# A change to a kernel

A Trainium2 kernel in raw Bass. Each change is traced through the code before it is run; then its result is given, and at the end why.

## The inputs

The reference program's inputs, by name, type and shape:

~~~text
x: float32 [32, 256, 256]
cond_1024: float32 [32, 256]
ctx_1024: float32 [32, 256, 256]
L0_xcond_W_mod: float32 [256, 1536]
L0_xcond_b_mod: float32 [1536]
L0_xcond_W_qkv: float32 [256, 768]
L0_xcond_b_qkv: float32 [768]
L0_xcond_W_proj: float32 [256, 256]
L0_xcond_b_proj: float32 [256]
L0_xcond_W_qc: float32 [256, 256]
L0_xcond_b_qc: float32 [256]
L0_xcond_W_kvc: float32 [256, 512]
L0_xcond_b_kvc: float32 [512]
L0_xcond_W_cproj: float32 [256, 256]
L0_xcond_b_cproj: float32 [256]
L0_xcond_W_mlp1: float32 [256, 1024]
L0_xcond_b_mlp1: float32 [1024]
L0_xcond_W_mlp2: float32 [1024, 256]
L0_xcond_b_mlp2: float32 [256]
~~~

## The kernel

This version passes the check below. Parts that the changes do not touch are left out, as marked.

~~~python
from contextlib import ExitStack
import concourse.bass as bass
from concourse import mybir
F32 = mybir.dt.float32
F16 = mybir.dt.float16
ALU = mybir.AluOpType
ACT = mybir.ActivationFunctionType
AX_X = mybir.AxisListType.X
P = 128
LN_EPS = 1e-6
TILES = 16
SHIFT_UNIT = 64.0
PLAN = {
    "max_self": (0, 0, 0), "exp_self": (0, 1, 6), "max_cross": (2, 1, 0), "exp_cross": (3, 0, 6),
    "load_x": (-2, 1, 13), "ln1": (-1, 0, 0), "norm1": (-1, 0, 6), "t1": (-1, 0, 8), "t1_hi": (-1, 0, 9),
    "t1_lo": (-1, 0, 10), "q": (-1, 0, 14), "q_hi": (-1, 0, 15), "q_lo": (-1, 0, 15), "stack_q": (-1, 1, 5),
    "k": (-1, 1, 2), "k_hi": (-1, 1, 2), "k_lo": (-1, 1, 6), "stack_k": (-1, 1, 6), "v": (-1, 1, 11),
    "v_hi": (-1, 1, 11), "split_self": (0, 0, 15), "m_self": (0, 1, 1), "m_copy_self": (0, 1, 2),
    "o_gather_self": (1, 0, 11), "o_recip_self": (1, 0, 12), "r_out_self": (1, 0, 15), "r_back_self": (1, 1, 1),
    "o_norm_self": (1, 1, 1), "o_hi_self": (1, 1, 3), "o_lo_self": (1, 1, 4), "rows_a": (0, 1, 1),
    "xr": (0, 1, 13), "proj": (1, 1, 6), "x2": (1, 1, 9), "x2_add": (1, 1, 12), "ln2": (1, 1, 13),
    "norm2": (2, 0, 1), "t2": (2, 0, 2), "t2_hi": (2, 0, 2), "t2_lo": (2, 0, 3), "qc": (2, 0, 5),
# ... lines 23 to 35 left out
BANK = {
# ... lines 37 to 39 left out
AHEAD = {
# ... lines 41 to 61 left out
PE_ORDER = ("m_self", "m_cross", "qc", "cproj", "tc", "kc", "t3", "mlp1_0", "mlp1_1", "mlp1_2", "mlp1_3", "vc", "t1",
            "proj", "mlp2", "q", "k", "v", "t2")
AV_AFTER = 6
class Batch:
    def __init__(self, n):
        self.n, self.pair, self.u = n, n // 2, n % 2
def moment(step, n):
    lag, half, slot = PLAN[step]
    return ((n + lag) * 2 + half) * TILES + slot - AHEAD.get(n, {}).get(step, 0)
# ... lines 71 to 86 left out
        def predecessors(turns):
            turns = [t[1:] for t in sorted(turns)]
            return dict(zip(turns[1:], turns))
# ... lines 90 to 93 left out
        for bank in set(BANK.values()):
# ... lines 95 to 98 left out
        self.last = max(max(at for _, at in self.steps), max(self.av))
def block_kernel(nc, x, cond, ctx_in, W_mod, b_mod, W_qkv, b_qkv, W_proj, b_proj, W_qc, b_qc, W_kvc, b_kvc,
                 W_cproj, b_cproj, W_mlp1, b_mlp1, W_mlp2, b_mlp2, out):
    NB, T, D = x.shape
    F = W_mlp1.shape[1]
    C, FC = D // P, F // P
    NH = 16
    HD = D // NH
    assert (NB, T, D, HD, C, FC) == (32, 256, 256, 16, 2, 8)
    PAIRS = NH // 2
    KINDS = ("self", "cross")
    line = Timeline(NB, KINDS)
    def slots(at, late_setup, last_setup=None):
        for slot in range(line.first, line.last + 1):
            if slot == 0:
                late_setup()
            if slot == 2 * TILES and last_setup:
                last_setup()
            at(slot, lambda step: line.steps.get((step, slot)))
    with ExitStack() as stack:
        def sb(name, shape, dt=F32):
            return stack.enter_context(nc.sbuf_tensor(name, shape, dt))
        def psum(name, banks):
            return stack.enter_context(nc.psum_tensor(name, [P, banks, 512], F32))
        def sem(name):
            return stack.enter_context(nc.semaphore(name))
        def sems(name):
            return [sem(f"{name}_{u}") for u in range(2)]
        max_ps, exp_ps, o_ps, dense_ps = psum("max_ps", 2), psum("exp_ps", 2), psum("o_ps", 1), psum("dense_ps", 3)
# ... lines 128 to 141 left out
        X = sb("X", [P, 2, 2, D])
        Ctx = sb("Ctx", [P, 2, D])
        XR = sb("XR", [P, 2, D])
        X2 = sb("X2", [P, 2, 2, D])
        XC = sb("XC", [P, 2, 2, D])
        X3 = sb("X3", [P, 2, D])
        Y = sb("Y", [P, 2, D])
        LN = ("1", "2", "c", "3")
# ... lines 150 to 157 left out
        rows_b = sb("rows_b", [P, 2, 2, D])
# ... lines 159 to 161 left out
        V = {k: sb(f"V_{k}", [P, 2, 2, NH, 2 * HD]) for k in KINDS}
# ... lines 163 to 167 left out
        o_sb = {k: sb(f"o_sb_{k}", [P, 2, C * T]) for k in KINDS}
        o_n = {k: sb(f"o_n_{k}", [P, C, T]) for k in KINDS}
        o_d = {k: sb(f"o_d_{k}", [P, 32]) for k in KINDS}
        o_r = {k: sb(f"o_r_{k}", [P, 32]) for k in KINDS}
        o_rb = {k: sb(f"o_rb_{k}", [P, C, T]) for k in KINDS}
        ot = {k: sb(f"ot_{k}", [P, 2, C, T], F16) for k in KINDS}
        G = sb("G", [P, FC, T])
        g_split = sb("g_split", [P, 2, FC, T], F16)
        def dram(name, shape, dt=F32):
            return nc.dram_tensor(name, shape, dt, kind="Internal").ap()
# ... lines 178 to 180 left out
        ready = {n: sem(f"ready_{n}") for n in BANK}
        taken = {n: sem(f"taken_{n}") for n in BANK}
        max_ready = {k: sem(f"max_ready_{k}") for k in KINDS}
        max_taken = {k: sem(f"max_taken_{k}") for k in KINDS}
# ... lines 185 to 188 left out
        o_copied = {k: sem(f"o_copied_{k}") for k in KINDS}
        o_recip = {k: sem(f"o_recip_{k}") for k in KINDS}
        o_mult = {k: sem(f"o_mult_{k}") for k in KINDS}
        ot_hi, ot_lo = ({k: sem(f"{n}_{k}") for k in KINDS} for n in ("ot_hi", "ot_lo"))
        stats_done, mv_done = ({k: sem(f"{n}_{k}") for k in LN} for n in ("stats", "mv"))
        norm_step = {k: sem(f"norm_step_{k}") for k in LN}
        hi_done = {n: sem(f"hi_{n}") for n in ("t1", "t2", "tc", "t3", "q", "k", "qc", "kc")}
        g_hi, g_lo = sem("g_hi"), sem("g_lo")
        xr_done, xc_done, xm_done = sem("xr_done"), sem("xc_done"), sem("xm_done")
        x2_done, y_done = sem("x2_done"), sem("y_done")
        x_in, c_in, stored = sems("x_in"), sems("c_in"), sems("stored")
        rows_a_in, rows_b_in = sems("rows_a_in"), sems("rows_b_in")
        stacked = {n: sems(f"stacked_{n}") for n in split}
        mrow_in = {k: sems(f"mrow_{k}") for k in KINDS}
        o_n_in, o_d_in, r_out, o_rb_in = (
            {k: sems(f"{n}_{k}") for k in KINDS} for n in ("o_n_in", "o_d_in", "r_out", "o_rb_in"))
        bias_in = sem("bias_in")
        setup_in, w_in = sem("setup_in"), [sem(f"w_in_{i}") for i in range(4)]
        w_hi_done, w_lo_done, late_in = sem("w_hi_done"), sem("w_lo_done"), sem("late_in")
        zeroed, ident_zero, ident_made, consts = sem("zeroed"), sem("ident_zero"), sem("ident_made"), sem("consts")
        pe_set, dve_set, act_set, sp_set = sem("pe_set"), sem("dve_set"), sem("act_set"), sem("sp_set")
        QKV_OF = {"q": "self", "k": "self", "qc": "cross", "kc": "cross"}
        STACK_DMAS = {"q": 6, "k": 6, "qc": 6, "kc": 6}
        PART = 3 * HD
        def dmas(b, n):
            return (b.pair + 1) * (16 * n)
        def wait_dmas_before(eng, pair_of_sems, b, n):
            if b.n == 0:
                return
            eng.wait_ge(pair_of_sems[1 - b.u], dmas(Batch(b.n - 1), n))
        def wait_count(eng, s, value):
            if value > 0:
                eng.wait_ge(s, value)
        def flat(t):
            return t[:].rearrange("p a b -> p (a b)")
# ... lines 224 to 227 left out
        W_ORDER = ("qkv", "mlp1", "kvc", "proj", "qc", "cproj", "mlp2")
        EARLY_W = W_ORDER[:-1]
        w_wait = {"qkv": (0, 16), "mlp1": (1, 16), "kvc": (2, 64), "proj": (2, 64), "qc": (2, 64), "cproj": (2, 64),
                  "mlp2": (3, 16)}
        STACKED_COLS = {"qkv": [(0, HD ** -0.5), (D, 1.0)], "qc": [(0, HD ** -0.5)], "kvc": [(0, 1.0)]}
        PLAIN_COLS = {"qkv": slice(2 * D, 3 * D), "qc": None, "kvc": slice(D, 2 * D)}
        def w_parts(name, w):
            parts = []
            for at, scale in STACKED_COLS.get(name, []):
                src = staged[name][:, :, at:at + D].rearrange("p k (g c a d) -> p k c a d g", g=4, c=C, a=2)
                dst = w[:, :, at:at + D].rearrange("p k (c a d g) -> p k c a d g", c=C, a=2, g=4)
                parts += [(src[:, k, c, a], dst[:, k, c, a], scale) for k in range(C) for c in range(C) for a in range(2)]
            cols = PLAIN_COLS.get(name, slice(0, w_shapes[name][1]))
            if cols is not None:
                parts.append((staged[name][:, :, cols], w[:, :, cols], 1.0))
            return parts
        def stacked_bias(src, at, a, c):
            return bass.AP(tensor=src.tensor, offset=at + 16 * a + 32 * c, ap=[[1, HD], [64, 4], [1, 1]])
        room = q_stack["cross"][:].rearrange("p u a b -> p (u a b)").bitcast(F32)
        MOD = room[0:NB, 0:6 * D]
# ... lines 248 to 264 left out
        def three(eng, dst, a_hi, a_lo, b_hi, b_lo, first=True, last=True):
            eng.matmul(dst, a_hi, b_hi, start=first, stop=False)
            eng.matmul(dst, a_hi, b_lo, start=False, stop=False)
            return eng.matmul(dst, a_lo, b_hi, start=False, stop=last)
# ... lines 269 to 271 left out
        def _(sp):
# ... lines 273 to 283 left out
            def load_weight(name):
                nc.sync.dma_start(staged[name], w_dram[name].rearrange("(k p) n -> p k n", p=P)
                                  ).then_inc(w_in[w_wait[name][0]], 16)
# ... lines 287 to 300 left out
            def late_setup():
                sp.wait_ge(dve_set, 12)
                nc.sync.dma_start(rows_a_dram[:, 0], MOD[:, 2 * D:3 * D]).then_inc(sp_set, 16)
                nc.sync.dma_start(rows_b_dram[:, 0], MOD[:, 5 * D:6 * D]).then_inc(sp_set, 16)
                nc.sync.dma_start(rows_a_dram[:, 1], gb_a).then_inc(sp_set, 16)
                nc.sync.dma_start(rows_b_dram[:, 1], gb_m).then_inc(sp_set, 16)
                nc.sync.dma_start(bc_dram, bc_row[0:1]).then_inc(sp_set, 16)
                sp.wait_ge(sp_set, 16 * 5)
                nc.sync.dma_start(bc_rows[:], bass.AP(tensor=bc_dram.tensor, offset=0, ap=[[0, P], [1, D]])).then_inc(sp_set, 16)
            def sp_wait(s, value):
                if value > 0:
                    sp.wait_ge(s, value)
            def load_x(b):
                sp_wait(xr_done, b.n - 1)
                sp_wait(norm_step["1"], (b.n - 1) * 3)
                nc.sync.dma_start(X[:, b.u], x[b.n:b.n + 1].rearrange("a (t p) d -> p (a t) d", p=P)
                                  ).then_inc(x_in[b.u], 16)
            def load_c(b):
                sp_wait(norm_step["c"], b.n * 3)
                nc.sync.dma_start(Ctx[:], ctx_in[b.n:b.n + 1].rearrange("a (t p) d -> p (a t) d", p=P)
                                  ).then_inc(c_in[b.u], 16)
            def load_rows(b, dst, src, s):
                row = src[b.n:b.n + 1].rearrange("a r d -> a (r d)")
                nc.sync.dma_start(dst[:, b.u].rearrange("p r d -> p (r d)"), row.to_broadcast([P, 2 * D])
                                  ).then_inc(s[b.u], 16)
            def do_stack(b, n):
                kind = QKV_OF[n]
                if kind == "cross" and b.n == 0:
                    sp.wait_ge(consts, 3)
                sp_wait(exp_ready[kind], (b.n - 1) * TILES)
                for sign, parts in ((1, (1, 2) if n[0] == "q" else (0, 1)), (0, (0,) if n[0] == "q" else (2,))):
                    sp_wait(hi_done[n] if sign else taken[n], b.n + 1)
                    stack_of = (q_stack if n[0] == "q" else k_stack)[kind]
                    for part in parts:
                        for ab in range(2):
                            at = 64 * ab + HD * part
                            nc.sync.dma_start(stack_of[at:at + HD, b.u], split[n][64 * ab:64 * ab + 64, sign]
                                              ).then_inc(stacked[n][b.u], 16)
            def mrow(b, kind):
                sp_wait(taken[f"m_{kind}"], b.n + 1)
                for ab in range(2):
                    nc.sync.dma_start(q_stack[kind][64 * ab + PART:64 * ab + PART + 2, b.u],
                                      mt[kind][16 * ab:16 * ab + 16]).then_inc(mrow_in[kind][b.u], 16)
            def o_gather(b, kind):
                sp_wait(o_recip[kind], b.n)
                sp_wait(o_copied[kind], b.n * 4 + 4)
                nc.sync.dma_start(o_d[kind][:], o_sb[kind][1:P:32].rearrange("p g (a e) -> p (g a) e", e=32)
                                  ).then_inc(o_d_in[kind][b.u], 16)
                sp_wait(ot_lo[kind], b.n)
                for g in range(2):
                    nc.sync.dma_start(o_n[kind][64 * g:64 * g + 64], o_sb[kind][0:P:2, g]
                                      ).then_inc(o_n_in[kind][b.u], 16)
            def r_store(b, kind):
                sp_wait(o_recip[kind], b.n + 1)
                flat = r_dram[kind][b.u].rearrange("j g (a e) -> (j g a) e", e=32)
                nc.sync.dma_start(flat, o_r[kind][:]).then_inc(r_out[kind][b.u], 16)
            def r_fetch(b, kind):
                sp_wait(r_out[kind][b.u], dmas(b, 1))
                sp_wait(o_mult[kind], b.n)
                for g in range(2):
                    rows = r_dram[kind][b.u, :, g]
                    (j_step, j_n), (e_step, e_n) = [tuple(v) for v in rows.ap]
                    nc.sync.dma_start(o_rb[kind][64 * g:64 * g + 64],
                                      bass.AP(tensor=rows.tensor, offset=rows.offset,
                                              ap=[[j_step, j_n], [0, HD], [e_step, e_n]])).then_inc(o_rb_in[kind][b.u], 16)
            def store(b):
                sp_wait(y_done, b.n + 1)
                nc.sync.dma_start(out[b.n:b.n + 1].rearrange("a (t p) d -> p (a t) d", p=P), Y[:]
                                  ).then_inc(stored[b.u], 16)
            def at(slot, due):
                if (b := due("load_x")):
                    load_x(b)
                if (b := due("rows_a")):
                    sp_wait(taken["proj"], b.n - 1)
                    load_rows(b, rows_a, rows_a_dram, rows_a_in)
                if (b := due("rows_b")):
                    sp_wait(taken["mlp2"], b.n - 1)
                    load_rows(b, rows_b, rows_b_dram, rows_b_in)
                if (b := due("load_c")):
                    load_c(b)
                for kind in KINDS:
                    if (b := due(f"m_copy_{kind}")):
                        mrow(b, kind)
                for n in split:
                    if (b := due(f"stack_{n}")):
                        do_stack(b, n)
                for kind in KINDS:
                    if (b := due(f"o_gather_{kind}")):
                        o_gather(b, kind)
                    if (b := due(f"r_out_{kind}")):
                        r_store(b, kind)
                    if (b := due(f"r_back_{kind}")):
                        r_fetch(b, kind)
                if (b := due("store")):
                    store(b)
            slots(at, late_setup)
            for u in range(2):
                sp.wait_ge(stored[u], 16 * NB // 2)
        @block.tensor
        def _(pe):
            pe.wait_ge(ident_made, 1)
            pe.wait_ge(dve_set, 1)
            for c in range(C):
                mm = pe.transpose(dense_ps[:, 0, c * NB:(c + 1) * NB], csil[:, c * P:(c + 1) * P], ident[0:NB, 0:NB])
            mm.then_inc(pe_set, 1)
            pe.wait_ge(dve_set, 2)
            for i in range(3):
                dst = (max_ps, max_ps, exp_ps)[i][0:NB, i % 2]
                for c in range(C):
                    mm = pe.matmul(dst, cT[:, c], (wm, wm2)[c][:, i * 512:(i + 1) * 512], start=c == 0, stop=c == C - 1)
            mm.then_inc(pe_set, 1)
            pe.wait_ge(dve_set, 3)
            for i, part in enumerate((0, 1, 3, 4)):
                for c in range(C):
                    mm = pe.transpose(dense_ps[:, 1, (2 * i + c) * NB:(2 * i + c + 1) * NB],
                                      MOD[:, part * D + c * P:part * D + (c + 1) * P], ident[0:NB, 0:NB])
            mm.then_inc(pe_set, 1)
            pe.wait_ge(dve_set, 5)
            pe.wait_ge(w_lo_done, 1)
# ... lines 420 to 453 left out
            def last_setup():
                pe.wait_ge(consts, 2)
            def tenant(b, unit):
                if (prev := line.tenant_before.get((unit, b.n))):
                    pe.wait_ge(taken[prev[0]], prev[1] + 1)
                return dense_ps[:, BANK[unit]]
            def turn(b, unit, k):
                pe.wait_ge(norm_step[k], b.n * 3 + 3)
                ps = tenant(b, unit)
                for c in range(C):
                    for t in range(2):
                        mm = pe.transpose(ps[:, c * T + t * P:c * T + (t + 1) * P], xn[k][:, t, c * P:(c + 1) * P], ident[:])
                mm.then_inc(ready[unit], 1)
            def features_out(b, unit, src, name, col):
                ps = tenant(b, unit)
                for m in range(2):
                    for c in range(C):
                        w = slice(col + m * P, col + (m + 1) * P)
                        mm = three(pe, ps[:, m * T:(m + 1) * T], w_hi[name][:, c, w], w_lo[name][:, c, w],
                                   src[:, 0, c], src[:, 1, c], c == 0, c == C - 1)
                mm.then_inc(ready[unit], 1)
            def tokens_out(b, unit, src, name, col):
                ps = tenant(b, unit)
                for t in range(2):
                    tok = slice(t * P, (t + 1) * P)
                    for c in range(C):
                        mm = three(pe, ps[:, t * D:(t + 1) * D], src[:, 0, c, tok], src[:, 1, c, tok],
                                   w_hi[name][:, c, col:col + D], w_lo[name][:, c, col:col + D], c == 0, c == C - 1)
                mm.then_inc(ready[unit], 1)
            def turn_maxima(b, kind):
                pe.wait_ge(mh_step[kind], b.n * 2 + 2)
                ps = tenant(b, f"m_{kind}")
                for qt in range(2):
                    mm = pe.transpose(ps[:, 0:P].bitcast(F16)[:, qt * P:(qt + 1) * P],
                                      mh_wide[kind][:, 32 * qt:32 * qt + P], ident16[:])
                mm.then_inc(ready[f"m_{kind}"], 1)
            def mlp2_part(b, part):
                t, half = part // 2, part % 2
                if part == 0:
                    pe.wait_ge(g_lo, b.n * 4 + 4)
                    tenant(b, "mlp2")
                ps = dense_ps[:, BANK["mlp2"]]
                tok = slice(t * P, (t + 1) * P)
                for f in range(half * FC // 2, (half + 1) * FC // 2):
                    mm = three(pe, ps[:, t * D:(t + 1) * D], g_split[:, 0, f, tok], g_split[:, 1, f, tok],
                               w_hi["mlp2"][:, f], w_lo["mlp2"][:, f], f == 0, f == FC - 1)
                if part == 3:
                    mm.then_inc(ready["mlp2"], 1)
            def maxima(kind, b, t):
                p = t // 2
                if t == 0:
                    for n in (("q", "k") if kind == "self" else ("qc", "kc")):
                        pe.wait_ge(stacked[n][b.u], dmas(b, STACK_DMAS[n]))
                    if (prev := line.max_before.get((kind, b.n))):
                        pe.wait_ge(max_taken[prev[0]], prev[1] * TILES + TILES)
                else:
                    pe.wait_ge(max_taken[kind], b.n * TILES + t)
                for qt in range(2):
                    for ab in range(2):
                        rows = slice(64 * ab, 64 * ab + PART)
                        mm = pe.matmul(max_ps[:, ab, qt * T:(qt + 1) * T], q_stack[kind][rows, b.u, p, qt * P:(qt + 1) * P],
                                       k_stack[kind][rows, b.u, p], start=True, stop=True, tile_position=(64 * ab, 0))
                        if qt == 1:
                            mm.then_inc(max_ready[kind], 1)
            def exps(kind, b, t):
                p = t // 2
# ... lines 520 to 548 left out
            def at(slot, due):
                if (m := line.max.get(slot)):
                    maxima(*m)
                if (e := line.exp.get(slot)):
                    exps(*e)
                if (v := line.av.get(slot)):
                    values(*v)
                for kind in KINDS:
                    if (b := due(f"m_{kind}")):
                        turn_maxima(b, kind)
                if (b := due("qc")):
                    pe.wait_ge(taken["t2"], b.n + 1)
                    features_out(b, "qc", xt["2"], "qc", 0)
                if (b := due("cproj")):
                    pe.wait_ge(ot_lo["cross"], b.n + 1)
                    tokens_out(b, "cproj", ot["cross"], "cproj", 0)
                if (b := due("tc")):
                    turn(b, "tc", "c")
                if (b := due("kc")):
                    pe.wait_ge(taken["tc"], b.n + 1)
                    features_out(b, "kc", xt["c"], "kvc", 0)
                if (b := due("t3")):
                    turn(b, "t3", "3")
                for i in range(4):
                    if (b := due(f"mlp1_{i}")):
                        pe.wait_ge(taken["t3"], b.n + 1)
                        features_out(b, f"mlp1_{i}", xt["3"], "mlp1", 2 * i * P)
                if (b := due("vc")):
                    tokens_out(b, "vc", xt["c"], "kvc", D)
                if (b := due("t1")):
                    turn(b, "t1", "1")
                if (b := due("proj")):
                    pe.wait_ge(ot_lo["self"], b.n + 1)
                    tokens_out(b, "proj", ot["self"], "proj", 0)
                for i in range(4):
                    if (b := due(f"mlp2_{i}")):
                        mlp2_part(b, i)
                if (b := due("q")):
                    pe.wait_ge(taken["t1"], b.n + 1)
                    features_out(b, "q", xt["1"], "qkv", 0)
                if (b := due("k")):
                    features_out(b, "k", xt["1"], "qkv", D)
                if (b := due("v")):
                    tokens_out(b, "v", xt["1"], "qkv", 2 * D)
                if (b := due("t2")):
                    turn(b, "t2", "2")
            slots(at, late_setup, last_setup)
        @block.scalar
        def _(act):
            def split_weight(name):
                s, value = w_wait[name]
                act.wait_ge(w_in[s], value)
                for src, dst, scale in w_parts(name, w_hi[name]):
                    last = nc.scalar.activation(dst, src, ACT.Copy, scale=scale)
                last.then_inc(w_hi_done, 1)
# ... lines 604 to 607 left out
            def late_setup():
                split_weight("mlp2")
            def turn_hi(b, unit, k, scales):
                act.wait_ge(ready[unit], b.n + 1)
                reader = {"1": "v", "2": "qc", "c": "vc", "3": "mlp1_3"}[k]
                wait_count(act, ready[reader], b.n)
                if scales is None:
                    last = nc.scalar.activation(xt[k][:, 0].rearrange("p c t -> p (c t)"), bank(unit), ACT.Copy)
                else:
                    for c in range(C):
                        last = nc.scalar.activation(xt[k][:, 0, c], bank(unit)[:, c * T:(c + 1) * T], ACT.Copy,
                                                    scale=scales[c])
                last.then_inc(hi_done[unit], 1)
            def bank(unit):
                return dense_ps[:, BANK[unit]]
            def project_hi(b, n, biases):
                act.wait_ge(ready[n], b.n + 1)
                wait_dmas_before(act, stacked[n], b, STACK_DMAS[n])
                for c in range(C):
                    last = nc.scalar.activation(split[n][:, 1, c], bank(n)[:, c * T:(c + 1) * T], ACT.Identity,
                                                bias=biases[c])
                last.then_inc(hi_done[n], 1)
            def keep_values(b, unit, kind):
                act.wait_ge(ready[unit], b.n + 1)
                wait_count(act, av_done[kind], (b.n - 1) * 4)
                nc.scalar.activation(V[kind][:, b.u].rearrange("p t h (e n) -> p (t h) e n", n=2)[:, :, :, 0],
                                     bank(unit).rearrange("p (h e) -> p h e", e=HD), ACT.Copy).then_inc(taken[unit], 1)
            act.wait_ge(consts, 1)
            def gelu_hi(b, i):
                act.wait_ge(taken[f"mlp1_{i}"], b.n + 1)
                if i == 0:
                    wait_count(act, ready["mlp2"], b.n)
                nc.scalar.activation(g_split[:, 0, 2 * i:2 * i + 2], G[:, 2 * i:2 * i + 2], ACT.Copy).then_inc(g_hi, 1)
            def at(slot, due):
                if (e := line.exp.get(slot)):
                    kind, b, t = e
                    if t % 4 == 0:
                        if t >= 8:
                            act.wait_ge(av_done[kind], b.n * 4 + t // 4 - 1)
                        elif (prev := line.exp_before.get((kind, b.n))):
                            act.wait_ge(av_done[prev[0]], prev[1] * 4 + t // 4 + 3)
                    act.wait_ge(exp_ready[kind], b.n * TILES + t + 2)
                    nc.scalar.activation(probs[:, t % 8:t % 8 + 2], exp_ps[:], ACT.Exp).then_inc(exp_taken[kind], 2)
                if (v := line.av.get(slot)):
                    kind, b, g = v
                    act.wait_ge(av_done[kind], b.n * 4 + g + 1)
                    if g == 0:
                        wait_dmas_before(act, o_d_in[kind], b, 1)
                        wait_dmas_before(act, o_n_in[kind], b, 2)
                    cols = slice((g % 2) * T, (g % 2 + 1) * T)
                    nc.scalar.activation(o_sb[kind][:, g % 2, (g // 2) * T:(g // 2 + 1) * T], o_ps[:, 0, cols], ACT.Copy).then_inc(o_copied[kind], 1)
                for kind in KINDS:
                    if (b := due(f"o_hi_{kind}")):
                        act.wait_ge(o_mult[kind], b.n + 1)
                        wait_count(act, ready["proj" if kind == "self" else "cproj"], b.n)
                        nc.scalar.activation(ot[kind][:, 0], o_n[kind][:], ACT.Copy).then_inc(ot_hi[kind], 1)
                if (b := due("tc_hi")):
                    turn_hi(b, "tc", "c", None)
                if (b := due("kc_hi")):
                    project_hi(b, "kc", [cols_c[:, C + c:C + c + 1] for c in range(C)])
                if (b := due("vc_hi")):
                    keep_values(b, "vc", "cross")
                if (b := due("t3_hi")):
                    if b.n == 0:
                        act.wait_ge(dve_set, 12)
                    turn_hi(b, "t3", "3", [cols_b_all[:, b.n, c:c + 1] for c in range(C)])
                if (b := due("gelu")):
                    nc.scalar.activation(gelu_primer[:], neg_half[:, 0:1], ACT.Gelu_apprx_tanh)
                    wait_count(act, g_lo, b.n * 4)
                    for i in range(4):
                        act.wait_ge(ready[f"mlp1_{i}"], b.n + 1)
                        for m in range(2):
                            f = 2 * i + m
                            last = nc.scalar.activation(G[:, f], bank(f"mlp1_{i}")[:, m * T:(m + 1) * T],
                                                        ACT.Gelu_apprx_tanh, bias=cols_b_all[:, b.n, C + f:C + f + 1])
                        last.then_inc(taken[f"mlp1_{i}"], 1)
                for i in range(4):
                    if (b := due(f"g_hi_{i}")):
                        gelu_hi(b, i)
                if (b := due("t1_hi")):
                    if b.n == 0:
                        act.wait_ge(dve_set, 6)
                    turn_hi(b, "t1", "1", [cols_a_all[:, b.n, 4 + c:5 + c] for c in range(C)])
                if (b := due("q_hi")):
                    project_hi(b, "q", [cols_a_all[:, b.n, c:c + 1] for c in range(C)])
                if (b := due("k_hi")):
                    project_hi(b, "k", [cols_a_all[:, b.n, C + c:C + c + 1] for c in range(C)])
                if (b := due("v_hi")):
                    keep_values(b, "v", "self")
                if (b := due("t2_hi")):
                    turn_hi(b, "t2", "2", None)
                if (b := due("qc_hi")):
                    project_hi(b, "qc", [cols_c[:, c:c + 1] for c in range(C)])
            slots(at, late_setup)
        @block.vector
        def _(dve):
# ... lines 704 to 708 left out
            def then(ins):
                links[0] += 1
                ins.then_inc(chain, 1)
                dve.wait_ge(chain, links[0])
# ... lines 713 to 717 left out
            def split_weight(name):
                dve.wait_ge(w_hi_done, W_ORDER.index(name) + 1)
                for (src, dst, scale), (_, hi, _) in zip(w_parts(name, w_lo[name]), w_parts(name, w_hi[name])):
                    last = nc.vector.scalar_tensor_tensor(out=dst, in0=src, scalar=scale, in1=hi,
                                                          op0=ALU.mult, op1=ALU.subtract)
                last.then_inc(w_lo_done, 1)
# ... lines 724 to 771 left out
                nc.vector.tensor_tensor(bc_row, exp_ps[0:NB, 0, 0:D], b_rows["cproj"], ALU.add)
                nc.vector.tensor_tensor(gb_m, MOD[:, 5 * D:6 * D], b_rows["mlp2"], ALU.mult).then_inc(dve_set, 1)
# ... lines 774 to 777 left out
            def bank(unit):
                return dense_ps[:, BANK[unit]]
            def statistics(b, k, src):
                for t in range(2):
                    last = nc.vector.bn_stats(stats[k][:, t], src[:, t])
                last.then_inc(stats_done[k], 1)
                dve.wait_ge(stats_done[k], b.n + 1)
                wait_count(dve, norm_step[k], b.n * 3)
                for t in range(2):
                    last = nc.vector.bn_aggr(mv[k][:, t], stats[k][:, t])
                last.then_inc(mv_done[k], 1)
            def turn_lo(b, unit, k, scales):
                dve.wait_ge(hi_done[unit], b.n + 1)
                if scales is None:
                    last = nc.vector.tensor_tensor(xt[k][:, 1].rearrange("p c t -> p (c t)"), bank(unit),
                                                   xt[k][:, 0].rearrange("p c t -> p (c t)"), ALU.subtract)
                else:
                    for c in range(C):
                        last = nc.vector.scalar_tensor_tensor(out=xt[k][:, 1, c], in0=bank(unit)[:, c * T:(c + 1) * T],
                                                              scalar=scales[c], in1=xt[k][:, 0, c],
                                                              op0=ALU.mult, op1=ALU.subtract)
                last.then_inc(taken[unit], 1)
            def project_lo(b, n, biases):
                dve.wait_ge(hi_done[n], b.n + 1)
                for c in range(C):
                    last = nc.vector.scalar_tensor_tensor(out=split[n][:, 0, c], in0=bank(n)[:, c * T:(c + 1) * T],
                                                          scalar=biases[c], in1=split[n][:, 1, c],
                                                          op0=ALU.add, op1=ALU.subtract)
                last.then_inc(taken[n], 1)
            def split_maxima(b, kind):
                wait_count(dve, ready[f"m_{kind}"], b.n)
                dve.wait_ge(max_taken[kind], (b.n + 1) * TILES)
                view = mh[kind].rearrange("p q a s r -> p (q a) s r")
                top = mx[kind][:].rearrange("p q a r -> p (q a) r")
                nc.vector.tensor_scalar_mul(view[:, :, 0], top, -1.0 / SHIFT_UNIT).then_inc(mh_step[kind], 1)
                dve.wait_ge(mh_step[kind], b.n * 2 + 1)
                nc.vector.scalar_tensor_tensor(out=view[:, :, 1], in0=top, scalar=-1.0 / SHIFT_UNIT, in1=view[:, :, 0],
                                               op0=ALU.mult, op1=ALU.subtract).then_inc(mh_step[kind], 1)
            def at(slot, due):
                for kind in KINDS:
                    if (b := due(f"split_{kind}")):
                        split_maxima(b, kind)
                    if (b := due(f"m_copy_{kind}")):
                        dve.wait_ge(ready[f"m_{kind}"], b.n + 1)
                        wait_dmas_before(dve, mrow_in[kind], b, 2)
                        nc.vector.tensor_copy(mt[kind][:], bank(f"m_{kind}")[0:32, 0:P].bitcast(F16)
                                              ).then_inc(taken[f"m_{kind}"], 1)
                if (m := line.max.get(slot)):
                    kind, b, t = m
                    dve.wait_ge(max_ready[kind], b.n * TILES + t + 2)
                    nc.vector.tensor_reduce(mx[kind][:, :, :, t // 2].rearrange("p q a -> p a q"),
                                            max_ps[:].rearrange("p a (q k) -> p a q k", q=2), AX_X, ALU.max
                                            ).then_inc(max_taken[kind], 2)
                if (b := due("ln1")):
                    dve.wait_ge(x_in[b.u], dmas(b, 1))
                    statistics(b, "1", X[:, b.u])
                for kind in KINDS:
                    if (b := due(f"o_recip_{kind}")):
                        dve.wait_ge(o_d_in[kind][b.u], dmas(b, 1))
                        wait_dmas_before(dve, r_out[kind], b, 1)
                        nc.vector.reciprocal(o_r[kind][:], o_d[kind][:]).then_inc(o_recip[kind], 1)
                    if (b := due(f"o_lo_{kind}")):
                        dve.wait_ge(ot_hi[kind], b.n + 1)
                        nc.vector.tensor_tensor(ot[kind][:, 1], o_n[kind][:], ot[kind][:, 0], ALU.subtract
                                                ).then_inc(ot_lo[kind], 1)
                if (b := due("x3")):
                    dve.wait_ge(ready["cproj"], b.n + 1)
                    dve.wait_ge(xc_done, b.n + 1)
                    wait_count(dve, y_done, b.n)
                    nc.vector.tensor_tensor(X3[:].rearrange("p t d -> p (t d)"), bank("cproj"),
                                            XC[:, b.u].rearrange("p t d -> p (t d)"), ALU.add).then_inc(taken["cproj"], 1)
                if (b := due("ln3")):
                    dve.wait_ge(taken["cproj"], b.n + 1)
                    statistics(b, "3", X3)
                if (b := due("tc_lo")):
# ... lines 853 to 857 left out
                if (b := due("x2")):
                    dve.wait_ge(ready["proj"], b.n + 1)
                    dve.wait_ge(rows_a_in[b.u], dmas(b, 1))
                    wait_count(dve, xc_done, b.n - 1)
                    nc.vector.tensor_tensor(X2[:, b.u], bank("proj").rearrange("p (t d) -> p t d", t=2),
                                            rows_a[:, b.u, 0:1].to_broadcast([P, 2, D]), ALU.mult).then_inc(taken["proj"], 1)
                if (b := due("ln2")):
                    dve.wait_ge(x2_done, b.n + 1)
                    statistics(b, "2", X2[:, b.u])
                if (b := due("t1_lo")):
                    turn_lo(b, "t1", "1", [cols_a_all[:, b.n, 4 + c:5 + c] for c in range(C)])
                if (b := due("q_lo")):
                    project_lo(b, "q", [cols_a_all[:, b.n, c:c + 1] for c in range(C)])
                if (b := due("k_lo")):
                    project_lo(b, "k", [cols_a_all[:, b.n, C + c:C + c + 1] for c in range(C)])
                if (b := due("y")):
                    dve.wait_ge(ready["mlp2"], b.n + 1)
                    dve.wait_ge(rows_b_in[b.u], dmas(b, 1))
                    wait_dmas_before(dve, stored, b, 1)
                    nc.vector.tensor_tensor(Y[:], bank("mlp2").rearrange("p (t d) -> p t d", t=2),
                                            rows_b[:, b.u, 0:1].to_broadcast([P, 2, D]), ALU.mult).then_inc(taken["mlp2"], 1)
                if (b := due("t2_lo")):
                    turn_lo(b, "t2", "2", None)
                if (b := due("qc_lo")):
                    project_lo(b, "qc", [cols_c[:, c:c + 1] for c in range(C)])
                if (b := due("lnc")):
                    dve.wait_ge(c_in[b.u], dmas(b, 1))
                    statistics(b, "c", Ctx)
            slots(at, late_setup)
        @block.gpsimd
        def _(pool):
# ... lines 889 to 900 left out
            def late_setup():
                pool.wait_ge(w_hi_done, len(W_ORDER))
                nc.gpsimd.tensor_tensor(w_lo["mlp2"][:], staged["mlp2"], w_hi["mlp2"][:], ALU.subtract).then_inc(consts, 1)
            def last_setup():
                pool.wait_ge(sp_set, 16 * 6)
                nc.gpsimd.memset(k_stack["cross"][:], SHIFT_UNIT).then_inc(consts, 1)
            def normalise(b, k, src):
                pool.wait_ge(mv_done[k], b.n + 1)
                nc.gpsimd.tensor_scalar(ve[k][:], mv[k][:, :, 1], LN_EPS, 1.0, ALU.add, ALU.mult).then_inc(norm_step[k], 1)
                nc.gpsimd.tensor_scalar(nm[k][:], mv[k][:, :, 0], -1.0, 0.0, ALU.mult, ALU.add)
                pool.wait_ge(norm_step[k], b.n * 3 + 1)
                nc.gpsimd.tensor_tensor(rs[k][:], ve[k][:], neg_half[:], ALU.pow).then_inc(norm_step[k], 1)
                pool.wait_ge(norm_step[k], b.n * 3 + 2)
                unit = {"1": "t1", "2": "t2", "c": "tc", "3": "t3"}[k]
                wait_count(pool, ready[unit], b.n)
                for t in range(2):
                    last = nc.gpsimd.tensor_scalar(xn[k][:, t], src[:, t], nm[k][:, t:t + 1], rs[k][:, t:t + 1],
                                                   ALU.add, ALU.mult)
                last.then_inc(norm_step[k], 1)
            def at(slot, due):
                for kind in KINDS:
                    if (b := due(f"o_norm_{kind}")):
                        pool.wait_ge(o_n_in[kind][b.u], dmas(b, 2))
                        pool.wait_ge(o_rb_in[kind][b.u], dmas(b, 2))
                        nc.gpsimd.tensor_tensor(o_n[kind][:], o_n[kind][:], o_rb[kind][:], ALU.mult).then_inc(o_mult[kind], 1)
                if (b := due("norm1")):
                    normalise(b, "1", X[:, b.u])
                if (b := due("xr")):
                    pool.wait_ge(rows_a_in[b.u], dmas(b, 1))
                    wait_count(pool, x2_done, b.n)
                    nc.gpsimd.tensor_tensor(XR[:], X[:, b.u], rows_a[:, b.u, 1:2].to_broadcast([P, 2, D]), ALU.add
                                            ).then_inc(xr_done, 1)
                if (b := due("x2_add")):
                    pool.wait_ge(taken["proj"], b.n + 1)
                    pool.wait_ge(xr_done, b.n + 1)
                    nc.gpsimd.tensor_tensor(X2[:, b.u], X2[:, b.u], XR[:], ALU.add).then_inc(x2_done, 1)
                if (b := due("xc")):
                    pool.wait_ge(x2_done, b.n + 1)
                    wait_count(pool, taken["cproj"], b.n - 1)
                    nc.gpsimd.tensor_tensor(XC[:, b.u], X2[:, b.u],
                                            bc_rows[:].rearrange("p (a d) -> p a d", a=1).to_broadcast([P, 2, D]), ALU.add
                                            ).then_inc(xc_done, 1)
                if (b := due("xm")):
                    pool.wait_ge(taken["cproj"], b.n + 1)
                    pool.wait_ge(rows_b_in[b.u], dmas(b, 1))
                    pool.wait_ge(norm_step["3"], b.n * 3 + 3)
                    nc.gpsimd.tensor_tensor(X3[:], X3[:], rows_b[:, b.u, 1:2].to_broadcast([P, 2, D]), ALU.add
                                            ).then_inc(xm_done, 1)
                if (b := due("norm3")):
                    normalise(b, "3", X3)
                if (b := due("y_add")):
                    pool.wait_ge(taken["mlp2"], b.n + 1)
                    pool.wait_ge(xm_done, b.n + 1)
                    nc.gpsimd.tensor_tensor(Y[:], Y[:], X3[:], ALU.add).then_inc(y_done, 1)
                for i in range(4):
                    if (b := due(f"g_lo_{i}")):
                        pool.wait_ge(g_hi, b.n * 4 + i + 1)
                        nc.gpsimd.tensor_tensor(g_split[:, 1, 2 * i:2 * i + 2], G[:, 2 * i:2 * i + 2],
                                                g_split[:, 0, 2 * i:2 * i + 2], ALU.subtract).then_inc(g_lo, 1)
                if (b := due("norm2")):
                    normalise(b, "2", X2[:, b.u])
                if (b := due("normc")):
                    normalise(b, "c", Ctx)
            slots(at, late_setup, last_setup)
_INS = ["x", "cond_1024", "ctx_1024"] + [f"L0_xcond_{n}" for n in (
    "W_mod", "b_mod", "W_qkv", "b_qkv", "W_proj", "b_proj", "W_qc", "b_qc", "W_kvc", "b_kvc",
    "W_cproj", "b_cproj", "W_mlp1", "b_mlp1", "W_mlp2", "b_mlp2")]
def kernel(**inputs):
# ... lines 969 to 973 left out
    for name in _INS:
        a = np.ascontiguousarray(inputs[name])
        arrays[f"in_{name}"] = a
        args.append(nc.dram_tensor(f"in_{name}", a.shape, mybir.dt.from_np(a.dtype), kind="ExternalInput").ap())
    args.append(nc.dram_tensor("out_x", inputs["x"].shape, F32, kind="ExternalOutput").ap())
# ... lines 979 to 981 left out
~~~

## The check

Each version is built for the chip and then run in the instruction-level simulator with its race detector on. The run must end, and the outputs must be finite and agree with the reference within bounds. A version can fail by a data race, a semaphore race, a deadlock, NaN or inf, wrong values, a read of memory that it has not written, or a refusal by the build. The simulator fills memory that was never written with NaN and refuses most reads of bytes that still belong to an earlier tile.

## Change 1, to the kernel above

~~~diff
--- before.py
+++ after.py
@@ -195,7 +195,7 @@
         hi_done = {n: sem(f"hi_{n}") for n in ("t1", "t2", "tc", "t3", "q", "k", "qc", "kc")}
         g_hi, g_lo = sem("g_hi"), sem("g_lo")
         xr_done, xc_done, xm_done = sem("xr_done"), sem("xc_done"), sem("xm_done")
-        x2_done, y_done = sem("x2_done"), sem("y_done")
+        x2_done, y_done, half_ready = sem("x2_done"), sem("y_done"), sem("half_ready")
         x_in, c_in, stored = sems("x_in"), sems("c_in"), sems("stored")
         rows_a_in, rows_b_in = sems("rows_a_in"), sems("rows_b_in")
         stacked = {n: sems(f"stacked_{n}") for n in split}
@@ -207,6 +207,7 @@
         w_hi_done, w_lo_done, late_in = sem("w_hi_done"), sem("w_lo_done"), sem("late_in")
         zeroed, ident_zero, ident_made, consts = sem("zeroed"), sem("ident_zero"), sem("ident_made"), sem("consts")
         pe_set, dve_set, act_set, sp_set = sem("pe_set"), sem("dve_set"), sem("act_set"), sem("sp_set")
+        LAST = NB - 1
         QKV_OF = {"q": "self", "k": "self", "qc": "cross", "kc": "cross"}
         STACK_DMAS = {"q": 6, "k": 6, "qc": 6, "kc": 6}
         PART = 3 * HD
@@ -341,6 +342,16 @@
                 for ab in range(2):
                     nc.sync.dma_start(q_stack[kind][64 * ab + PART:64 * ab + PART + 2, b.u],
                                       mt[kind][16 * ab:16 * ab + 16]).then_inc(mrow_in[kind][b.u], 16)
+            def o_gather_last(b, kind):
+                sp_wait(ot_lo[kind], b.n)
+                sp_wait(o_mult[kind], b.n)
+                for c in range(C):
+                    sp_wait(o_copied[kind], b.n * 4 + 2 * c + 2)
+                    for g in range(2):
+                        nc.sync.dma_start(o_rb[kind][64 * g:64 * g + 64, c], o_sb[kind][1:P:2, g, c * T:(c + 1) * T]
+                                          ).then_inc(o_n_in[kind][b.u], 16)
+                        nc.sync.dma_start(o_n[kind][64 * g:64 * g + 64, c], o_sb[kind][0:P:2, g, c * T:(c + 1) * T]
+                                          ).then_inc(o_n_in[kind][b.u], 16)
             def o_gather(b, kind):
                 sp_wait(o_recip[kind], b.n)
                 sp_wait(o_copied[kind], b.n * 4 + 4)
@@ -364,6 +375,12 @@
                                       bass.AP(tensor=rows.tensor, offset=rows.offset,
                                               ap=[[j_step, j_n], [0, HD], [e_step, e_n]])).then_inc(o_rb_in[kind][b.u], 16)
             def store(b):
+                if b.n == LAST:
+                    for t in range(2):
+                        sp_wait(y_done, b.n + 1 + t)
+                        nc.sync.dma_start(out[b.n:b.n + 1, t * P:(t + 1) * P].rearrange("a p d -> p (a d)"), Y[:, t]
+                                          ).then_inc(stored[b.u], 16)
+                    return
                 sp_wait(y_done, b.n + 1)
                 nc.sync.dma_start(out[b.n:b.n + 1].rearrange("a (t p) d -> p (a t) d", p=P), Y[:]
                                   ).then_inc(stored[b.u], 16)
@@ -386,16 +403,16 @@
                         do_stack(b, n)
                 for kind in KINDS:
                     if (b := due(f"o_gather_{kind}")):
-                        o_gather(b, kind)
-                    if (b := due(f"r_out_{kind}")):
+                        (o_gather_last if kind == "cross" and b.n == LAST else o_gather)(b, kind)
+                    if (b := due(f"r_out_{kind}")) and not (kind == "cross" and b.n == LAST):
                         r_store(b, kind)
-                    if (b := due(f"r_back_{kind}")):
+                    if (b := due(f"r_back_{kind}")) and not (kind == "cross" and b.n == LAST):
                         r_fetch(b, kind)
                 if (b := due("store")):
                     store(b)
             slots(at, late_setup)
             for u in range(2):
-                sp.wait_ge(stored[u], 16 * NB // 2)
+                sp.wait_ge(stored[u], 16 * NB // 2 + 16 * (u == LAST % 2))
         @block.tensor
         def _(pe):
             pe.wait_ge(ident_made, 1)
@@ -490,13 +507,17 @@
             def mlp2_part(b, part):
                 t, half = part // 2, part % 2
                 if part == 0:
+                    pe.wait_ge(g_lo, b.n * 4 + 2)
+                    tenant(b, "mlp2")
+                if part == 1:
                     pe.wait_ge(g_lo, b.n * 4 + 4)
-                    tenant(b, "mlp2")
                 ps = dense_ps[:, BANK["mlp2"]]
                 tok = slice(t * P, (t + 1) * P)
                 for f in range(half * FC // 2, (half + 1) * FC // 2):
                     mm = three(pe, ps[:, t * D:(t + 1) * D], g_split[:, 0, f, tok], g_split[:, 1, f, tok],
                                w_hi["mlp2"][:, f], w_lo["mlp2"][:, f], f == 0, f == FC - 1)
+                if part == 1 and b.n == LAST:
+                    mm.then_inc(half_ready, 1)
                 if part == 3:
                     mm.then_inc(ready["mlp2"], 1)
             def maxima(kind, b, t):
@@ -657,7 +678,7 @@
                     cols = slice((g % 2) * T, (g % 2 + 1) * T)
                     nc.scalar.activation(o_sb[kind][:, g % 2, (g // 2) * T:(g // 2 + 1) * T], o_ps[:, 0, cols], ACT.Copy).then_inc(o_copied[kind], 1)
                 for kind in KINDS:
-                    if (b := due(f"o_hi_{kind}")):
+                    if (b := due(f"o_hi_{kind}")) and not (kind == "cross" and b.n == LAST):
                         act.wait_ge(o_mult[kind], b.n + 1)
                         wait_count(act, ready["proj" if kind == "self" else "cproj"], b.n)
                         nc.scalar.activation(ot[kind][:, 0], o_n[kind][:], ACT.Copy).then_inc(ot_hi[kind], 1)
@@ -682,7 +703,7 @@
                                                         ACT.Gelu_apprx_tanh, bias=cols_b_all[:, b.n, C + f:C + f + 1])
                         last.then_inc(taken[f"mlp1_{i}"], 1)
                 for i in range(4):
-                    if (b := due(f"g_hi_{i}")):
+                    if (b := due(f"g_hi_{i}")) and b.n < LAST - 1:
                         gelu_hi(b, i)
                 if (b := due("t1_hi")):
                     if b.n == 0:
@@ -832,11 +853,20 @@
                     dve.wait_ge(x_in[b.u], dmas(b, 1))
                     statistics(b, "1", X[:, b.u])
                 for kind in KINDS:
-                    if (b := due(f"o_recip_{kind}")):
+                    if (b := due(f"o_recip_{kind}")) and kind == "cross" and b.n == LAST:
+                        dve.wait_ge(ready["cproj"], b.n)
+                        for c in range(C):
+                            dve.wait_ge(o_n_in[kind][b.u], b.pair * 16 * 2 + 16 * 4 * (c + 1))
+                            then(nc.vector.reciprocal(o_rb[kind][:, c], o_rb[kind][:, c]))
+                            then(nc.vector.tensor_tensor(o_n[kind][:, c], o_n[kind][:, c], o_rb[kind][:, c], ALU.mult))
+                            then(nc.vector.tensor_copy(ot[kind][:, 0, c], o_n[kind][:, c]))
+                            last = nc.vector.tensor_tensor(ot[kind][:, 1, c], o_n[kind][:, c], ot[kind][:, 0, c], ALU.subtract)
+                        last.then_inc(ot_lo[kind], 1)
+                    elif b:
                         dve.wait_ge(o_d_in[kind][b.u], dmas(b, 1))
                         wait_dmas_before(dve, r_out[kind], b, 1)
                         nc.vector.reciprocal(o_r[kind][:], o_d[kind][:]).then_inc(o_recip[kind], 1)
-                    if (b := due(f"o_lo_{kind}")):
+                    if (b := due(f"o_lo_{kind}")) and not (kind == "cross" and b.n == LAST):
                         dve.wait_ge(ot_hi[kind], b.n + 1)
                         nc.vector.tensor_tensor(ot[kind][:, 1], o_n[kind][:], ot[kind][:, 0], ALU.subtract
                                                 ).then_inc(ot_lo[kind], 1)
@@ -870,12 +900,32 @@
                     project_lo(b, "q", [cols_a_all[:, b.n, c:c + 1] for c in range(C)])
                 if (b := due("k_lo")):
                     project_lo(b, "k", [cols_a_all[:, b.n, C + c:C + c + 1] for c in range(C)])
-                if (b := due("y")):
+                if (b := due("y")) and b.n == LAST:
+                    dve.wait_ge(rows_b_in[b.u], dmas(b, 1))
+                    wait_dmas_before(dve, stored, b, 1)
+                    dve.wait_ge(xm_done, b.n + 1)
+                    for t in range(2):
+                        dve.wait_ge(half_ready if t == 0 else ready["mlp2"], 1 if t == 0 else b.n + 1)
+                        then(nc.vector.tensor_tensor(Y[:, t], bank("mlp2")[:, t * D:(t + 1) * D], rows_b[:, b.u, 0], ALU.mult))
+                        nc.vector.tensor_tensor(Y[:, t], Y[:, t], X3[:, t], ALU.add).then_inc(y_done, 1)
+                elif b:
                     dve.wait_ge(ready["mlp2"], b.n + 1)
                     dve.wait_ge(rows_b_in[b.u], dmas(b, 1))
                     wait_dmas_before(dve, stored, b, 1)
                     nc.vector.tensor_tensor(Y[:], bank("mlp2").rearrange("p (t d) -> p t d", t=2),
                                             rows_b[:, b.u, 0:1].to_broadcast([P, 2, D]), ALU.mult).then_inc(taken["mlp2"], 1)
+                for i in range(4):
+                    if (b := due(f"g_hi_{i}")) and b.n >= LAST - 1:
+                        dve.wait_ge(taken[f"mlp1_{i}"], b.n + 1)
+                        if i == 0:
+                            dve.wait_ge(ready["mlp2"], b.n)
+                            dve.wait_ge(g_hi, b.n * 4)
+                            dve.wait_ge(g_lo, b.n * 4)
+                        nc.vector.tensor_copy(g_split[:, 0, 2 * i:2 * i + 2], G[:, 2 * i:2 * i + 2]).then_inc(g_hi, 1)
+                    if (b := due(f"g_lo_{i}")) and b.n >= LAST - 1:
+                        dve.wait_ge(g_hi, b.n * 4 + i + 1)
+                        nc.vector.tensor_tensor(g_split[:, 1, 2 * i:2 * i + 2], G[:, 2 * i:2 * i + 2],
+                                                g_split[:, 0, 2 * i:2 * i + 2], ALU.subtract).then_inc(g_lo, 1)
                 if (b := due("t2_lo")):
                     turn_lo(b, "t2", "2", None)
                 if (b := due("qc_lo")):
@@ -919,7 +969,7 @@
                 last.then_inc(norm_step[k], 1)
             def at(slot, due):
                 for kind in KINDS:
-                    if (b := due(f"o_norm_{kind}")):
+                    if (b := due(f"o_norm_{kind}")) and not (kind == "cross" and b.n == LAST):
                         pool.wait_ge(o_n_in[kind][b.u], dmas(b, 2))
                         pool.wait_ge(o_rb_in[kind][b.u], dmas(b, 2))
                         nc.gpsimd.tensor_tensor(o_n[kind][:], o_n[kind][:], o_rb[kind][:], ALU.mult).then_inc(o_mult[kind], 1)
@@ -948,12 +998,12 @@
                                             ).then_inc(xm_done, 1)
                 if (b := due("norm3")):
                     normalise(b, "3", X3)
-                if (b := due("y_add")):
+                if (b := due("y_add")) and b.n < LAST:
                     pool.wait_ge(taken["mlp2"], b.n + 1)
                     pool.wait_ge(xm_done, b.n + 1)
                     nc.gpsimd.tensor_tensor(Y[:], Y[:], X3[:], ALU.add).then_inc(y_done, 1)
                 for i in range(4):
-                    if (b := due(f"g_lo_{i}")):
+                    if (b := due(f"g_lo_{i}")) and b.n < LAST - 1:
                         pool.wait_ge(g_hi, b.n * 4 + i + 1)
                         nc.gpsimd.tensor_tensor(g_split[:, 1, 2 * i:2 * i + 2], G[:, 2 * i:2 * i + 2],
                                                 g_split[:, 0, 2 * i:2 * i + 2], ALU.subtract).then_inc(g_lo, 1)
~~~

### Trace

**Step 1: inventory, in the diff's order.**
- New semaphore `half_ready`; new constant `LAST = 31`.
- `o_gather_last`: 8 DMAs from `o_sb` into `o_rb` and `o_n`, all incrementing `o_n_in[kind][b.u]`.
- `store`: two DMAs for batch 31, waiting for `y_done` 32 and 33. The final wait on `stored[1]` grows by 16.
- SP dispatch: batch 31 cross uses `o_gather_last` and drops `r_store` and `r_fetch`.
- `mlp2_part`: part 0 waits for `g_lo` at 4n+2, part 1 at 4n+4; part 1 of batch 31 increments `half_ready`.
- ACT: `o_hi_cross` dropped for 31, `g_hi_i` dropped for 30 and 31.
- DVE: new cross normalisation at `o_recip_cross` for 31, `o_lo_cross` dropped, `y` split by token half, and `g_hi`/`g_lo` work for 30 and 31.
- Pool: `o_norm_cross` and `y_add` dropped for 31, `g_lo_i` dropped for 30 and 31.

**Step 2: data moved by `o_gather_last`.** ACT writes `o_sb[kind][:, g % 2, (g // 2) * T:...]`. Groups 0 and 1 therefore fill columns of c=0, and groups 2 and 3 those of c=1. The waits `b.n * 4 + 2 * c + 2` are 126 and 128, which match. Source `[1:P:2, g, 256 cols]` is 64 partitions by 256, and the destination is the same. The old gather took denominators from partitions 1, 33, 65 and 97 only; the new one takes all odd ones. `keep_values` writes only `n=0` of each `(e n)` pair, so odd columns come from setup. That fill is left out, as is `values`; whether every odd column holds 1.0 cannot be read here.

**Step 3: old contents.** Is `o_rb` still read for batch 30? Its last reader is Pool's product; `sp_wait(o_mult[kind], 31)` covers it. For `o_n`, the last readers are ACT's `o_hi` and DVE's `o_lo` of batch 30, and `sp_wait(ot_lo[kind], 31)` follows both. In `ot`, the old reader is `cproj` of 30; `dve.wait_ge(ready["cproj"], b.n)` is 31 and closes that.

**Step 4: counts on `o_n_in["cross"][1]`.** Odd batches 1 to 29 are 15 batches of 2 DMAs: 480. `b.pair * 16 * 2` with pair 15 is 480. The DVE waits are 544 for c=0 and 608 for c=1. SP issues four DMAs for c=0 (+64) and four for c=1 (+64), so the totals agree and nothing hangs.

Can the c=1 DMAs supply part of the 544? Between the groups SP executes only `sp_wait(o_copied[kind], 128)`. That is ACT's progress on `o_sb`, not completion of the c=0 DMAs, and not DVE's wait. ACT's copies for groups 2 and 3 do not depend on the gather either: at g=0 they wait on `o_n_in[0]` for batch 30. So all eight DMAs may be in flight, with the semaphore at 480 plus any mix. "DMA: Bandwidth & Descriptors" of the Trainium skill says a DMA's increments come from engines that finish independently, completion is not FIFO per issuing engine, and two in-flight DMAs on one semaphore let a wait pass early. For example, three c=0 DMAs (48) and 16 increments from c=1 reach 544 while the fourth c=0 DMA is still writing.

DVE then runs `reciprocal(o_rb[kind][:, c], ...)` on c=0 unordered with that write. Does another wait cover it? Before the c=0 operations stand only `ready["cproj"] >= 31` and this wait; neither closes it. The threshold can be met by different increments. The printed code otherwise keeps partial thresholds apart, with `sems(...)` by parity and `w_in` as four semaphores waited at 16 or at the total of 64.

**Step 5: remaining DVE normalisation.** Reciprocal, multiply and copy are each wrapped in `then`, so each read follows a wait. The last subtract of c=0 precedes c=1's chained operations, and `ot_lo` is incremented by the last subtract of c=1. Operands are SBUF with start partition 0, so legal. No `ot_hi`, `o_recip` or `o_mult` of batch 31 cross has a printed waiter left.

**Step 6: `store` and `y`.** Odd batches give 15 + 2 = 17 DMAs, 272, equal to `16 * NB // 2 + 16`. `y_done` is 31 from Pool for batches 0 to 30. DVE's wait on `stored[0]` for batch 30 implies 31 was reached, so DVE's increments give 32 and 33 cleanly. `xm_done` 32 precedes the reading of `X3`. `rows_b[:, b.u, 0]` is `[P, D]`, as is each half of the bank.

**Step 7: the halved bank.** `mlp2` has one bank: t=0 in columns 0 to 255, t=1 in 256 to 511. After part 1 of batch 31, `half_ready` rises and DVE reads columns 0 to 255 while PE runs parts 2 and 3 into the same bank and all quadrants. Is that ordered? Nothing makes PE wait for DVE. "PSUM — Partial Sum Buffer" of the Trainium skill names disjoint columns of one bank accessed by two engines as a collision. Bytes do not overlap, so an address-based detector may stay silent; the bank access is unsafe on the chip. ACT's reads of alternating halves of the one-bank `o_ps` hint at similar overlap, but `values` is left out.

**Step 8: `g_hi`/`g_lo` on DVE.** At batch 30, i=0 waits for `ready["mlp2"]` 30, `g_hi` 120 and `g_lo` 120, so ACT's and Pool's increments are finished before DVE's begin. At batch 31 the values are 31, 124 and 124, all DVE's own. `G` is complete by `taken[f"mlp1_{i}"]`. Part 0 reads f 0 to 3, groups i=0 and 1, so 4n+2 suffices; part 1 first needs f 4 to 7 and waits for 4n+4. The order by slot rests partly on left-out `PLAN` lines.

**Step 9: weighing.** The first fault met is in step 4: the wait for 544 can be satisfied by increments of the second group, making a semaphore race with a data race on `o_rb` and `o_n` behind it. The bank overlap of step 7 comes later in batch 31. No count leads to a hang. The forecast is a semaphore race on `o_n_in["cross"][1]`; the chance left for a pass is that the detector treats DMAs from one queue as ordered.

Verdict before the run: it fails with a semaphore race (chance of passing: 20 in 100).

### Result

The version failed with a semaphore race.

~~~text
SemaphoreRace: SP (I-2527) increments semaphore 213:o_n_in_cross_1 from 544 to 560 and is not ordered after DVE (I-26448)'s wait for it >= 544, which can be met by SP (I-2522) (incremented it to 496), SP (I-2523) (incremented it to 512), SP (I-2524) (incremented it to 528), SP (I-2525) (incremented it to 544) and also by SP (I-2523) (incremented it to 512), SP (I-2524) (incremented it to 528), SP (I-2525) (incremented it to 544) and this update: on hardware the wait may pass after either.
~~~

## Trying a fix

Step 4 found this: I-2522 to I-2525 are the c=0 DMAs, I-2527 the first c=1 DMA, all on `o_n_in_cross_1`, waited at 544. Each group can have its own semaphore; `o_rb_in["cross"][1]`, unused in batch 31 since `r_fetch` is dropped, also rests at 480.

~~~diff
--- before.py
+++ after.py
@@ -350,7 +350,7 @@
                     for g in range(2):
                         nc.sync.dma_start(o_rb[kind][64 * g:64 * g + 64, c], o_sb[kind][1:P:2, g, c * T:(c + 1) * T]
-                                          ).then_inc(o_n_in[kind][b.u], 16)
+                                          ).then_inc((o_n_in, o_rb_in)[c][kind][b.u], 16)
                         nc.sync.dma_start(o_n[kind][64 * g:64 * g + 64, c], o_sb[kind][0:P:2, g, c * T:(c + 1) * T]
-                                          ).then_inc(o_n_in[kind][b.u], 16)
+                                          ).then_inc((o_n_in, o_rb_in)[c][kind][b.u], 16)
             def o_gather(b, kind):
                 sp_wait(o_recip[kind], b.n)
@@ -857,5 +857,5 @@
                         dve.wait_ge(ready["cproj"], b.n)
                         for c in range(C):
-                            dve.wait_ge(o_n_in[kind][b.u], b.pair * 16 * 2 + 16 * 4 * (c + 1))
+                            dve.wait_ge((o_n_in, o_rb_in)[c][kind][b.u], b.pair * 16 * 2 + 16 * 4)
                             then(nc.vector.reciprocal(o_rb[kind][:, c], o_rb[kind][:, c]))
                             then(nc.vector.tensor_tensor(o_n[kind][:, c], o_n[kind][:, c], o_rb[kind][:, c], ALU.mult))
~~~

Each semaphore goes from 480 to exactly 544, so each wait needs all four DMAs of its half. Pool's earlier waits at 480 precede `o_mult` 31, which SP awaits before either group. No semaphore is added. The bank overlap of step 7 is untouched and could show if the detector judges by bank; the odd columns of `V`, likely 1.0, rest on left-out setup. Those two doubts weigh moderately against a pass. Chance of passing: 80 in 100.

The patched version failed with a data race.

~~~text
PsumBankConflict: PSUM bank conflict (core 0): DVE READ(dense_ps) and the earlier PE WRITE(dense_ps) both use PSUM bank 6, partitions 0-31, and nothing orders them: the earlier instruction is PE instruction #13032 and engine DVE is only synchronized with PE instructions through #13012. Two engines may not access one 2048-byte PSUM bank within the same 32-partition quadrant at the same time, reads included and whether or not their bytes overlap (here partitions 0-127 on PE and 0-127 on DVE): the bank is one single-ported RAM per partition and the hardware does not arbitrate. On trn2 the NEFF runs to completion and NRT reports TRAINIUM_NC_ERROR_TYPE_PSUM_COLLISION (NRT_EXEC_COMPLETED_WITH_ERR, code 1004), a colliding read can return corrupted data and a colliding Activation or DVE write is mostly dropped; measured for every pairing of a PE write, an Activation read or write and a DVE read or write in one block, clean across quadrants and across banks. Order the two with a semaphore wait, or put them on different banks. (neuron-cc's scheduler fences such pairs, in a pass concourse does 
~~~

### A second try, on top of the first

The first fault is gone; another that it hid now shows. The text, cut at its end, says DVE reads bank 6 after PE #13032 wrote it, while DVE is synchronized only through #13012. `max_ps`, `exp_ps` and `o_ps` take five banks, so bank 6 is `dense_ps[:, 1]`, likely `BANK["mlp2"]`. This is the overlap of step 7: `half_ready` rises with part 1, DVE's t=0 product reads columns 0 to 255, and PE runs parts 2 and 3 into the same bank. The added `half_ready` wait set it off. A repair must wait or separate the banks; a PE wait would shorten the overlap the change sought. `max_ps` is idle by then: DVE's last reduction precedes the `g_lo` increments that part 1 awaits. Batch 31's t=1 half goes there.

~~~diff
--- before.py
+++ after.py
@@ -512,5 +512,5 @@
                 if part == 1:
                     pe.wait_ge(g_lo, b.n * 4 + 4)
-                ps = dense_ps[:, BANK["mlp2"]]
+                ps = max_ps[:, 0] if b.n == LAST and t == 1 else dense_ps[:, BANK["mlp2"]]
                 tok = slice(t * P, (t + 1) * P)
                 for f in range(half * FC // 2, (half + 1) * FC // 2):
@@ -907,5 +907,6 @@
                     for t in range(2):
                         dve.wait_ge(half_ready if t == 0 else ready["mlp2"], 1 if t == 0 else b.n + 1)
-                        then(nc.vector.tensor_tensor(Y[:, t], bank("mlp2")[:, t * D:(t + 1) * D], rows_b[:, b.u, 0], ALU.mult))
+                        half = max_ps[:, 0] if t == 1 else bank("mlp2")
+                        then(nc.vector.tensor_tensor(Y[:, t], half[:, t * D:(t + 1) * D], rows_b[:, b.u, 0], ALU.mult))
                         nc.vector.tensor_tensor(Y[:, t], Y[:, t], X3[:, t], ALU.add).then_inc(y_done, 1)
                 elif b:
~~~

After part 1 of batch 31, PE no longer writes the bank that DVE reads, and DVE reads `max_ps` only after `ready["mlp2"]` reaches 32. The t=1 group starts at f=0 and ends at f=7 in one bank, so its accumulation is whole. No count changes. A left-out user of `max_ps` in the tail or a hidden third fault, such as the odd columns of `V`, remains possible, but neither looks likely. Chance of passing: 85 in 100.

The patched version passed the check.

The pass confirms that separate semaphores and a separate bank for t=1 clear both reported faults, in the simulator only, as the patched version was not run on a chip. The patch cures them: nothing new is waited for, PE may still run parts 2 and 3 while DVE works on t=0, and no part of the change is given up. That `BANK["mlp2"]` is 1 was a guess at a left-out line; the message, which names bank 6, and the pass fit it. That `max_ps` is idle when part 2 of batch 31 begins rests partly on left-out lines (`PLAN`, `exps`); the pass fits that too.

## Why change 1 failed

The first rule is that of "DMA: Bandwidth & Descriptors" of the Trainium skill: with two DMAs in flight on one semaphore, a wait for less than their total can pass before the earlier one has landed. The old `o_gather` was protected because Pool waited for `dmas(b, 2)`, the total of both DMAs on `o_n_in`.

The second fault is against the rule that the message states: two engines may not be in one bank and the same 32-partition quadrant at once, even on disjoint columns, and the hardware does not arbitrate. Before the change DVE read the `mlp2` bank only after `ready["mlp2"]`, which part 3 increments, so PE had finished all four parts.

Either fault could give wrong values on a chip: the wait can pass while the data is still stale, and a colliding read mostly gets wrong data. No version was run on a chip.

The trace in hindsight. The forecast was right on the first fault. Step 4 decided it, with the semaphore, threshold and mix of increments that the message names. Step 7 decided the second, which the first had hidden; its doubt whether the detector would see the overlap is settled, since the check judges by bank and quadrant and not by bytes. Its hint of a similar overlap in `o_ps` is not borne out, since the kernel before the change and the patched version pass the same check.

Step 8 is false in "At batch 31 the values are 31, 124 and 124, all DVE's own". `ready["mlp2"]` at 31 is incremented by PE. Of the 124 on `g_hi` and on `g_lo`, 120 come from ACT and Pool in batches 0 to 29, and DVE adds 4.

Steps 2 and 7 (`values`, the fill of `V`) and step 8 (`PLAN`) rested partly on left-out lines. The pass settles in the simulator that odd columns serve as denominators.

To carry over. When one gather is split into groups that are waited for separately, check that a later group's increments on the same semaphore are ordered after the earlier group's wait, or after the increments which that wait counts. If they are ordered after neither, the partial threshold does not show which group landed. When a PSUM result is split so that one half is read early, check that another engine is not still writing the other half into the same bank and the same 32-partition quadrants.
